# A change to a kernel

A Trainium2 kernel in raw Bass. Each change is traced through the code before it is run; then its result is given, and at the end why.

## The inputs

From the reference program:

~~~python
kernel_name = 'mk_sandwich_d1_jaxref_r8_2447eb'
_drawn_inputs = setup_inputs
def setup_inputs(seed: int=0):
    np.random.seed(seed)
    _w = jnp.asarray
    def _L0_attn_setup():
        import jax, jax.numpy as jnp
        import numpy as np
        EMBED_DIM = 256
        N_HEADS = 16
        HEAD_DIM = EMBED_DIM // N_HEADS
        B, T = (2, 256)
        def rope(x, pos):
            half = HEAD_DIM // 2
            freqs = 10000.0 ** (-jnp.arange(half, dtype=jnp.float32) / half)
            theta = pos[:, None].astype(jnp.float32) * freqs[None, :]
            sin = jnp.sin(theta)[None, None, :, :]
            cos = jnp.cos(theta)[None, None, :, :]
            x1 = x[..., 0::2]
            x2 = x[..., 1::2]
            return jnp.concatenate([x1 * cos - x2 * sin, x1 * sin + x2 * cos], axis=-1)
        key = jax.random.key(seed)
        k1, k2, k3, k4, k5 = jax.random.split(key, 5)
        bound_qkv = 1.0 / np.sqrt(EMBED_DIM)
        return {'x': jax.random.normal(k1, (B, T, EMBED_DIM), dtype=jnp.float32), 'w_qkv': jax.random.uniform(k2, (3 * EMBED_DIM, EMBED_DIM), minval=-bound_qkv, maxval=bound_qkv), 'b_qkv': jax.random.uniform(k3, (3 * EMBED_DIM,), minval=-bound_qkv, maxval=bound_qkv), 'w_out': jax.random.uniform(k4, (EMBED_DIM, EMBED_DIM), minval=-bound_qkv, maxval=bound_qkv), 'b_out': jax.random.uniform(k5, (EMBED_DIM,), minval=-bound_qkv, maxval=bound_qkv)}
    _L0_attn_in = _L0_attn_setup()
    def _L0_ffn_setup():
        import jax, jax.numpy as jnp
        import numpy as np
        B, S, D, H = (4, 256, 256, 1024)
        def fwht(x):
            orig_shape = x.shape
            n = orig_shape[-1]
            x = x.reshape(-1, n)
            h = 1
            while h < n:
                xb = x.reshape(-1, n // (2 * h), 2, h)
                a = xb[:, :, 0, :]
                b = xb[:, :, 1, :]
                x = jnp.stack([a + b, a - b], axis=2).reshape(-1, n)
                h *= 2
            scale = jnp.asarray(1.0 / np.sqrt(n), dtype=x.dtype)
            return (x * scale).reshape(orig_shape)
        key = jax.random.key(seed)
        kx, k1, k2, k3 = jax.random.split(key, 4)
        x = jax.random.normal(kx, (B, S, D), dtype=jnp.float32)
        W1 = jax.random.normal(k1, (H, D), dtype=jnp.float32) * (1.0 / np.sqrt(D))
        W2 = jax.random.normal(k2, (D, H), dtype=jnp.float32) * (1.0 / np.sqrt(H))
        W3 = jax.random.normal(k3, (H, D), dtype=jnp.float32) * (1.0 / np.sqrt(D))
        return {'x': x, 'W1': W1, 'W2': W2, 'W3': W3}
    _L0_ffn_in = _L0_ffn_setup()
    _d = {'L0_attn_x': _L0_attn_in['x'], 'L0_attn_w_qkv': _L0_attn_in['w_qkv'], 'L0_attn_b_qkv': _L0_attn_in['b_qkv'], 'L0_attn_w_out': _L0_attn_in['w_out'], 'L0_attn_b_out': _L0_attn_in['b_out'], 'L0_ffn_W1': _L0_ffn_in['W1'], 'L0_ffn_W2': _L0_ffn_in['W2'], 'L0_ffn_W3': _L0_ffn_in['W3']}
    _x0 = _d['L0_attn_x']
    _d['L0_attn_x'] = jax.random.normal(jax.random.fold_in(jax.random.key(seed), 1), (4, 512, 256), dtype=_x0.dtype)
    del _x0
    return _d
def setup_inputs(seed=0):
    import zlib
    import numpy as np
    out = dict(_drawn_inputs(seed))
    spreads = {}
    factors = {}
    for name, (base, spread) in spreads.items():
        noise = np.random.default_rng([zlib.crc32(name.encode()), seed]).standard_normal(out[name].shape)
        drawn = base * np.exp(spread * noise) if base else spread * noise
        out[name] = jnp.asarray(drawn.astype(out[name].dtype))
    for name, factor in factors.items():
        out[name] = (out[name] * factor).astype(out[name].dtype)
    return out
~~~

## The kernel

This version passes the check below. Parts that the changes do not touch are left out, as marked.

~~~python
from contextlib import ExitStack
import concourse.bass as bass
from concourse import mybir
F32 = mybir.dt.float32
F32R = mybir.dt.float32r
BF16 = mybir.dt.bfloat16
ALU = mybir.AluOpType
ACT = mybir.ActivationFunctionType
AX = mybir.AxisListType
BATCHES, TOKENS, DIM, HIDDEN, HEADS = 4, 512, 256, 1024, 16
HEAD = DIM // HEADS
P = 128
TILES = TOKENS // P
CH = DIM // P
HCH = HIDDEN // P
PAIRS = HEADS // 2
GROUPS = HEADS // 4
HALF = HEAD // 2
EPS = 1e-5
X_BANK = [0, 1, 2, 5]
H_BANK = [5, 3, 5, 3]
N_BANK = [5, 7, 5, 7]
Y_BANK = [6, 4]
PV_LAG = 6
SCALE = HEAD ** -0.5
W2_SCALE = HIDDEN ** -0.5
QK_ROWS = 3 * 2 * HEAD
MAX_ROWS = 2 * HEADS
KEY_COL = [0, 512, 1024, 896]
P_COLS = 1280
UNITS = []
# ... lines 32 to 34 left out
N_SCORES = len(UNITS)
# ... lines 36 to 38 left out
N_UNITS = len(UNITS)
SCORE_NO = [sum(u[0] == "scores" for u in UNITS[:n]) for n in range(N_UNITS)]
def unit_banks(early):
    banks = [4 + n % 2 for n in range(min(early, N_UNITS))]
    order = [0, 1, 2, 3, 4, 5]
    banks += [order[n % 6] for n in range(N_UNITS - len(banks))]
    return banks[:-1] + [5]
MIX = """o0 o1 d0 d1 n0 n1 q0 l0 l1 e0 c0 o2 d2 y0 o3 s0 n2 y1 l2 d3 s1 n3 y2 v0 l3 q1 r0 y3 s2 s3 e1 c1 t0
    v1 e2 c2 q2 R0 r1 R1 w0 R2 R3 t1 q3 w1 r2 e3 c3 N0 N1 N2 t2 r3 N3 t3 H0 L0 H1 L1 H2 L2 H3 L3 u0 u1
    u2 u3""".split()
FIRST_MIX = "e0 c0 q0 e1 c1 q1 r0 q2 t0 r1 e2 c2 q3 t1 e3 c3 r2 t2 r3 t3".split()
MIX_LAST = """o0 o1 d0 d1 n0 n1 l0 l1 o2 d2 y0 s0 n2 o3 y1 l2 d3 s1 n3 y2 v0 l3 y3 s2 s3 v1 R0 R1 w0 R2 R3 w1 N0
# ... lines 51 to 54 left out
    def some(n):
        nonlocal early
        for _ in range(n):
            steps.append(("unit", next(units), 0))
            early += 1
# ... lines 60 to 78 left out
UNITS_AFTER = [(0, 0, 0), (3, 2, 0), (1, 3, 0), (4, 1, 0), (4, 0, 0), (4, 5, 0), (5, 6, 0), (4, 2, 0), (0, 0, 3)]
STEPS, EARLY_UNITS = feed_forward_steps(UNITS_AFTER)
STEPS_LAST, _ = feed_forward_steps(None)
UNIT_BANKS = unit_banks(EARLY_UNITS)
FIRST_UNIT_BANKS = [4 + n % 4 for n in range(N_UNITS - 1)] + [5]
PROBS = 10
FIRST_SELECTOR = [None, 0, 2, 9]
FIRST_TRANSFORM = [-1, -1, -1, -1, -1, 4, 8, 13]
FIRST_W2_PARTS = [14, 19]
ROOT_AFTER = 5
EARLY_SEND = (False, True)
NORMS = {"x": range(4), "y0": range(2), "y1": range(2, 4), "h0": range(2), "h1": range(2, 4),
         "z0": range(2), "z1": range(2, 4)}
LN_STEPS = {n: len(r) + 6 for n, r in NORMS.items()}
def layer_kernel(nc, x, w_qkv, b_qkv, w_out, b_out, w1, w3, w2, rope, hadamard, eye, mask, selector, out):
    ctx = ExitStack()
    with ctx:
        def sb(name, shape, dt=F32):
            return ctx.enter_context(nc.sbuf_tensor(name, shape, dt))
        def sem(name):
            return ctx.enter_context(nc.semaphore(name))
        wqkv_s = sb("wqkv_s", [P, 2, CH, 3 * DIM], F32R)
        wo_s = sb("wo_s", [P, 2, CH, DIM], F32R)
        w1_s = sb("w1_s", [P, 2, CH, HIDDEN], F32R)
        w3_s = sb("w3_s", [P, 2, CH, HIDDEN], F32R)
        w2_s = sb("w2_s", [P, 2, HCH, DIM], F32R)
        bias_s = sb("bias_s", [P, 4 * DIM], F32R)
        sixty_fourth = sb("sixty_fourth", [P, P], F32R)
        rope_t = sb("rope_t", [P, TILES, 2, 2 * HALF])
        ident = sb("ident", [P, P])
        ident_r = sb("ident_r", [P, P], F32R)
        ident_b = sb("ident_b", [P, P], BF16)
        mask_b = sb("mask_b", [P, P], BF16)
        q_t = sb("q_t", [P, PAIRS, TOKENS], F32R)
        k_t = sb("k_t", [P, HEADS, TOKENS], F32R)
        xt = q_t[:, 0:4, :].rearrange("p (s c) t -> p s c t", s=2)
        v_t = sb("v_t", [P, TILES, HEADS, 2 * HEAD])
        def arena(name, words):
            start = nc.sbuf_base
            sb(name, [P, words])
            def place(tensor, shape, dt=F32, word=0):
                words_used = 1
                for n in shape[1:]:
                    words_used *= n
                assert word + words_used <= words
                return nc.alloc_sbuf_tensor_at(tensor, shape, dt, offset=start + 4 * word)
            return place
        place = arena("attend_arena", PROBS * P_COLS)
        probs = place("probs", [P, PROBS, P_COLS])
        qk_s = place("qk_s", [P, 2, 4, TOKENS], F32R)
        qk_b = place("qk_b", [P, 2, 512], word=4096)
        rot = place("rot", [P, 2, 512], word=5120)
        rot_s = place("rot_s", [P, 512], word=6144)[:, :]
        gate = place("gate", [P, 2, TOKENS], word=6656)
        hid_s = place("hid_s", [P, 2, 2, TOKENS], F32R, word=7680)
        raw_bias = place("raw_bias", [P, 4 * DIM], word=9216)[:, :]
        bias_h = place("bias_h", [P, 4 * DIM], F32R, word=10240)[:, :]
        raw_wqkv = place("raw_wqkv", [P, CH * 3 * DIM], word=6656)[:, :]
        raw_wo = place("raw_wo", [P, CH * DIM], word=8192)[:, :]
        had = place("had", [P, P], word=11264)[:, :]
        had_s = place("had_s", [P, 2, P], F32R, word=11264 + P)
        mask_f = place("mask_f", [P, P], word=11264 + 3 * P)[:, :]
        sel = place("sel", [P, HEADS], word=11264 + 4 * P)[:, :]
        place = arena("turned_arena", 2 * CH * TOKENS)
        xt2 = place("xt2", [P, 2, CH, TOKENS], F32R)
        raw_w1 = place("raw_w1", [P, CH * HIDDEN])[:, :]
        o_t = sb("o_t", [P, GROUPS, TOKENS])
        xa = sb("xa", [P, TILES, DIM])
        xy = sb("xy", [P, 2, TILES, DIM])
        xr, y = xy[:, 0, :, :], xy[:, 1, :, :]
        raw_w2 = o_t[:, :, :].rearrange("p a b -> p (a b)")
        raw_w3 = xy[:, :, :, :].rearrange("p a b c -> p (a b c)")
        maxima = sb("maxima", [P, 2, HEADS])
        max_s = sb("max_s", [P, 2, 2, HEADS], F32R)
        recip = sb("recip", [P, 2, HEADS])
        stats = {n: sb("stats_" + n, [P, len(r), 6]) for n, r in NORMS.items()}
        nw = {n: sb("nw_" + n, [P, 6, len(r)]) for n, r in NORMS.items()}
        minus_half = sb("minus_half", [P, TILES])
        spare = sb("spare", [P, 1])
        rstd = {n: sb("rstd_" + n, [P, TILES]) for n in ("x", "y", "h", "z")}
        shift = {n: sb("shift_" + n, [P, TILES]) for n in ("x", "y", "h", "z")}
        scratch = nc.dram_tensor("qk_scratch", [2, 2 * DIM, TOKENS], F32, kind="Internal").ap()
        q_words, k_words = q_t[:, :, :].bitcast(F32), k_t[:, :, :].bitcast(F32)
        ps = ctx.enter_context(nc.psum_tensor("ps", [P, 8, 512], F32))
        names = """x_in w_qkv_in eye_in selector_in bias_in const_in w2_in w_in xr_in
            scratch_in scratch_in_late qk_in qk_in_late out_sent
            split_h split_l w2_h w2_l made_sel zeroed eyes_made half_made bias_h bias_l had_made
            transformed transformed_h transformed_l ones_made
            var_x var_y0 var_y1 var_h0 var_h1 var_z0 var_z1 ln_x ln_y0 ln_y1 ln_h0 ln_h1 ln_z0 ln_z1
            root_x root_y0 root_y1 root_h0 root_h1 root_z0 root_z1
            norm_x turned_x xt_h xt_l qk_done v_done qk_copied v_copied roped_c roped_s rotated
            turned_qk qk_h qk_l cutting scored maxed max_h max_l max_turned rows_in
            st_done exp_done masked pv_done o_copied
            turned_o recips normed turned_n on_h on_l y_done resid norm_h turned_h xt2_h xt2_l
            up_done silu_done hidden hid_h hid_l down_half down_done norm_z final""".split()
        S = {n: sem("s_" + n) for n in names}
        block = ctx.enter_context(nc.Block())
        def bank(n, cols=512):
            return ps[:, n, 0:cols]
        def triple(eng, o, lhs, rhs, first, last, skip=False):
            for n, (i, j) in enumerate(((0, 0), (0, 1), (1, 0))):
                ins = eng.matmul(o, lhs(i), rhs(j), start=first and n == 0, stop=last and n == 2,
                                 skip_group_check=skip)
            return ins
        @block.sync
        def _(sp):
            def load_x(b):
                xv = x[bass.ds(b * TOKENS, TOKENS), :].rearrange("(t p) d -> p t d", p=P)
                sp.dma_start(xa[:, :, :], xv).then_inc(S["x_in"], 16)
            def load_xr(b):
                xv = x[bass.ds(b * TOKENS, TOKENS), :].rearrange("(t p) d -> p t d", p=P)
                sp.dma_start(xr, xv).then_inc(S["xr_in"], 16)
            def pack_qk(b, early_send):
                def halves(half):
                    return slice(half * TOKENS // 2, (half + 1) * TOKENS // 2)
                def send(half):
                    for s, done in ((0, "qk_h"), (1, "qk_l")):
                        sp.wait_ge(S[done], b * TILES + (half + 1) * TILES // 2)
                        sp.dma_start(scratch[s, :, halves(half)].rearrange("(c p) t -> p c t", p=P),
                                     qk_s[:, s, :, halves(half)].bitcast(F32))\
                          .then_inc(S["scratch_in" if half == 0 else "scratch_in_late"], 16)
                def fetch_k(half):
                    c = halves(half)
                    sp.wait_ge(S["scratch_in" if half == 0 else "scratch_in_late"], b * 32 + 32)
                    for j, ks in enumerate((0, 1, 0)):
                        kp = scratch[ks, DIM:2 * DIM, c].rearrange("(a e p) t -> e p a t", e=2, p=HEAD)
                        for e in range(2):
                            dst = k_words[32 * j + HEAD * e:32 * j + HEAD * e + HEAD, :, c]
                            sp.dma_start(dst.rearrange("p (a e) t -> p e a t", e=2)[:, e, :, :], kp[e])\
                              .then_inc(S["qk_in" if half == 0 else "qk_in_late"], 16)
                def fetch_q(half):
                    c = halves(half)
                    for j, qs in enumerate((0, 0, 1)):
                        sp.dma_start(q_words[32 * j:32 * j + 32, :, c],
                                     scratch[qs, 0:DIM, c].rearrange("(a p) t -> p a t", p=32))\
                          .then_inc(S["qk_in" if half == 0 else "qk_in_late"], 16)
                send(0)
                fetch_k(0)
# ... lines 217 to 225 left out
            def store(b):
                for half in range(2):
                    tiles = slice(2 * half, 2 * half + 2)
                    sp.wait_ge(S["final"], b * TILES + 2 * half + 2)
                    ov = out[bass.ds(b * TOKENS + half * (TOKENS // 2), TOKENS // 2), :].rearrange("(t p) d -> p t d", p=P)
                    sp.dma_start(ov, y[:, tiles, :]).then_inc(S["out_sent"], 16)
            sp.dma_start(sel[QK_ROWS:P, :], selector).then_inc(S["selector_in"], 16)
            load_x(0)
            sp.dma_start(raw_wqkv.rearrange("p (c n) -> p c n", c=CH),
                         w_qkv.rearrange("(c p) n -> p c n", p=P)).then_inc(S["w_qkv_in"], 16)
            sp.dma_start(ident[:, :], eye).then_inc(S["eye_in"], 16)
            sp.dma_start(raw_bias[:, 0:3 * DIM], b_qkv.partition_broadcast(P)).then_inc(S["bias_in"], 16)
            sp.dma_start(raw_bias[:, 3 * DIM:], b_out.partition_broadcast(P)).then_inc(S["bias_in"], 16)
# ... lines 239 to 241 left out
            sp.dma_start(rope_t[:, :, :, :].rearrange("p t a b -> p t (a b)"),
                         rope.rearrange("(t p) a -> p t a", p=P)).then_inc(S["const_in"], 16)
            sp.dma_start(mask_f, mask).then_inc(S["const_in"], 16)
            for w, raw in ((w_out, raw_wo), (w1, raw_w1), (w3, raw_w3)):
                sp.dma_start(raw.rearrange("p (c n) -> p c n", c=CH), w.rearrange("(c p) n -> p c n", p=P))\
                  .then_inc(S["w_in"], 16)
            sp.wait_ge(S["zeroed"], 2)
            pack_qk(0, EARLY_SEND[0])
            load_x(1)
            sp.wait_ge(S["split_l"], 4)
            load_xr(0)
            pack_qk(1, EARLY_SEND[1])
# ... lines 254 to 265 left out
        def _(pe):
            def turn_x(b, t):
                pe.wait_ge(S["norm_x"], b * TILES + t + 1)
                for c in range(CH):
                    ins = pe.transpose(ps[:, X_BANK[t], c * P:c * P + P], xa[:, t, c * P:c * P + P], ident[:, :])
                ins.then_inc(S["turned_x"], 1)
            def qkv(b, t):
                if t == 0:
# ... lines 274 to 288 left out
            def turn_qk(b, t):
                pe.wait_ge(S["rotated"], b * TILES + t + 1)
                if t >= 1:
                    pe.wait_ge(S["qk_l"], b * TILES + t)
                for c in range(4):
                    ins = pe.transpose(ps[:, 7, c * P:c * P + P], rot[:, t % 2, c * P:c * P + P], ident[:, :])
                ins.then_inc(S["turned_qk"], 1)
            def score_unit(b, n, banks):
                kind, qt, heads = UNITS[n]
                before = [i for i in range(n) if banks[i] == banks[n]]
                if n == 0:
                    pe.wait_ge(S["qk_in"], (b + 1) * 144)
                    pe.wait_ge(S["qk_l"], b * TILES + TILES)
                if kind == "scores" and qt == TILES // 2 and heads[0] == 0:
                    pe.wait_ge(S["qk_in_late"], (b + 1) * 144)
                if before:
                    if UNITS[before[-1]][0] == "turn":
                        pe.wait_ge(S["rows_in"], 2 * (b * TILES + UNITS[before[-1]][1] + 1))
                    else:
                        pe.wait_ge(S["maxed"], b * N_SCORES + SCORE_NO[before[-1]] + 1)
                else:
                    if banks[n] < 4:
                        pe.wait_ge(S["hidden"], b * HCH)
                o = ps[:, banks[n], :]
                if kind == "turn":
                    pe.wait_ge(S["max_l"], b * TILES + qt + 1)
                    pe.transpose(o[0:MAX_ROWS, 0:P].bitcast(F32R), max_s[:, qt % 2, :, :].rearrange("p s h -> p (s h)"),
                                 ident_r[:, :]).then_inc(S["max_turned"], 1)
                    return
                keys = (qt + 1) * P
                for i, h in enumerate(heads):
                    pe.matmul(o[:, i * keys:(i + 1) * keys], q_t[0:QK_ROWS, h // 2, qt * P:qt * P + P],
                              k_t[0:QK_ROWS, h, 0:keys], start=(i == 0), stop=False, skip_group_check=True)
                    ins = pe.matmul(o[:, (i + 1) * keys - P:(i + 1) * keys], ident_b[:, :], mask_b[:, :],
                                    start=False, stop=(i == len(heads) - 1), skip_group_check=True)
                ins.then_inc(S["scored"], 1)
            def score_t(b, h):
                if h >= 2:
                    pe.wait_ge(S["exp_done"], b * HEADS + h - 1)
                for kt in range(TILES):
                    col = 3 * (h % 2) * 512 + KEY_COL[kt]
                    n = TOKENS - kt * P
                    ins = pe.matmul(ps[:, col // 512, col % 512:col % 512 + n], k_t[:, h, kt * P:kt * P + P],
                                    q_t[:, h // 2, kt * P:TOKENS], start=(kt != 3), stop=(kt != 1), skip_group_check=True)
                ins.then_inc(S["st_done"], 1)
            def values(b, g, kt):
                if kt == 0:
                    if g == 0:
                        pe.wait_ge(S["norm_z"], b * TILES + TILES)
                    pe.wait_ge(S["masked"], b * HEADS + 4 * g + 4)
                    if g >= 2:
                        pe.wait_ge(S["o_copied"], b * GROUPS + g - 1)
                for j in range(4):
                    h = 4 * g + j
                    ins = pe.matmul(ps[32 * j:32 * j + 32, 6 + g % 2, kt * P:TOKENS], v_t[:, kt, h, :],
                                    probs[:, h % PROBS, KEY_COL[kt]:KEY_COL[kt] + TOKENS - kt * P],
                                    start=(kt == 0), stop=(kt == TILES - 1), skip_group_check=True)
                if kt == TILES - 1:
                    ins.then_inc(S["pv_done"], 1)
            def attend(b, ahead):
                pe.wait_ge(S["rows_in"], 2 * (b + 1) * TILES - 1)
                pe.wait_ge(S["maxed"], (b + 1) * N_SCORES)
                for h in range(HEADS + PV_LAG):
                    if h == 1:
# ... lines 353 to 361 left out
            def turn_o(b, t):
                if t == 0:
                    pe.wait_ge(S["o_copied"], b * GROUPS + GROUPS)
                if t >= 2:
                    pe.wait_ge(S["normed"], b * TILES + t - 1)
                for g in range(GROUPS):
                    ins = pe.transpose(ps[:, 3 + t % 2, g * P:g * P + P], o_t[:, g, t * P:t * P + P], ident[:, :])
                ins.then_inc(S["turned_o"], 1)
            def turn_n(b, t):
                pe.wait_ge(S["normed"], b * TILES + t + 1)
                if t >= 2:
                    pe.wait_ge(S["on_l"], b * TILES + t - 1)
                for c in range(CH):
                    ins = pe.transpose(ps[:, N_BANK[t], c * P:c * P + P], y[:, t, c * P:c * P + P], ident[:, :])
                ins.then_inc(S["turned_n"], 1)
            def out_product(b, t):
                pe.wait_ge(S["on_l"], b * TILES + t + 1)
                if t % 2:
                    pe.wait_ge(S["var_y%d" % (t // 2)], b * LN_STEPS["y0"] + 1)
                o = ps[:, Y_BANK[t // 2], (t % 2) * DIM:(t % 2) * DIM + DIM]
                for c in range(CH):
                    triple(pe, o, lambda s: xt2[:, s, c, t * P:t * P + P],
                           lambda s: wo_s[:, s, c, :], c == 0 and t % 2 == 0, False, skip=True)
                pe.matmul(o, sixty_fourth[:, :], bias_s[:, 3 * DIM:4 * DIM], start=False, stop=t % 2 == 1,
                          skip_group_check=True).then_inc(S["y_done"], 1)
            def turn_h(b, t):
                pe.wait_ge(S["norm_h"], b * TILES + t + 1)
                if t >= 2:
                    pe.wait_ge(S["xt2_l"], b * TILES + t - 1)
                for c in range(CH):
                    ins = pe.transpose(ps[:, H_BANK[t], c * P:c * P + P], y[:, t, c * P:c * P + P], ident[:, :])
                ins.then_inc(S["turned_h"], 1)
            def mix(b, order):
                for m in order:
                    t = int(m[1]) if m[1:].isdigit() else 0
                    if m[0] == "q":
                        qkv(b + 1, t)
                    elif m[0] == "r":
                        turn_qk(b + 1, t)
                    elif m[0] == "o":
                        turn_o(b, t)
                    elif m[0] == "n":
                        turn_n(b, t)
                    elif m[0] == "y":
                        out_product(b, t)
                    elif m[0] == "H":
                        turn_h(b, t)
                    elif m[0] == "u":
                        up(b, 0, t)
            def up(b, a, i):
                half, n = i // 2, i % 2
                if a == 0 and n == 0:
                    pe.wait_ge(S["xt2_l"], b * TILES + 2 * half + 2)
                if a >= 2 and i == 0:
                    pe.wait_ge(S["hidden"], b * HCH + a - 1)
                w, c = (w1_s, w3_s)[n], slice(half * TOKENS // 2, (half + 1) * TOKENS // 2)
                for k in range(CH):
                    ins = triple(pe, ps[:, 2 * (a % 2) + n, c], lambda s: w[:, s, k, a * P:a * P + P],
                                 lambda s: xt2[:, s, k, c], k == 0 and half == 0, k == CH - 1 and half == 1, skip=True)
                if i == 3:
                    ins.then_inc(S["up_done"], 1)
            def down(b, a, t):
                if t == 0:
                    pe.wait_ge(S["hid_l"], b * HCH + a + 1)
                ins = triple(pe, ps[:, 6 + t // 2, (t % 2) * DIM:(t % 2) * DIM + DIM],
                             lambda s: hid_s[:, a % 2, s, t * P:t * P + P], lambda s: w2_s[:, s, a, :],
                             a == 0 and t % 2 == 0, a == HCH - 1 and t % 2 == 1, skip=True)
                if a == HCH - 1 and t == TILES // 2 - 1:
                    ins.then_inc(S["down_half"], 1)
                if t == TILES - 1:
                    ins.then_inc(S["down_done"], 1)
            def feed_forward(b, steps):
                for kind, n, i in steps:
                    if kind == "up":
                        up(b, n, i)
                    elif kind == "down":
                        down(b, n, i)
                    elif kind == "unit":
                        score_unit(b + 1, n, UNIT_BANKS)
            def transform(c):
                for i in range(HCH):
                    sign = bin(i & c).count("1") % 2
                    for s in range(2):
                        ins = pe.matmul(ps[:, c // 2, (c % 2) * DIM:(c % 2) * DIM + DIM], had_s[:, sign, :],
                                        w2_s[:, s, i, :], start=(c % 2 == 0 and i == 0 and s == 0),
                                        stop=(c % 2 == 1 and i == HCH - 1 and s == 1), skip_group_check=True)
                ins.then_inc(S["transformed"], 1)
            pe.wait_ge(S["eye_in"], 16)
            for t in range(TILES):
                turn_x(0, t)
            pe.wait_ge(S["split_l"], 1)
            pe.wait_ge(S["bias_h"], 2)
            pe.wait_ge(S["bias_l"], 1)
            mix(-1, FIRST_MIX)
            pe.wait_ge(S["had_made"], 2)
            pe.wait_ge(S["w2_l"], 1)
            pe.wait_ge(S["v_copied"], TILES)
            for c in range(HCH):
                if FIRST_TRANSFORM[c] < 0:
                    transform(c)
            pe.wait_ge(S["eyes_made"], 3)
            for n in range(N_UNITS):
                score_unit(0, n, FIRST_UNIT_BANKS)
                for c in range(HCH):
                    if FIRST_TRANSFORM[c] == n:
                        transform(c)
            pe.wait_ge(S["made_sel"], 4)
            pe.wait_ge(S["ones_made"], 1)
            pe.wait_ge(S["split_l"], 4)
            pe.wait_ge(S["transformed_l"], 1)
            for b in range(BATCHES - 1):
                attend(b, True)
                mix(b, MIX)
                feed_forward(b, STEPS)
            attend(BATCHES - 1, False)
            mix(BATCHES - 1, MIX_LAST)
            feed_forward(BATCHES - 1, STEPS_LAST)
        @block.scalar
        def _(act):
            def high(b, t, turned, src, dst, done):
                act.wait_ge(S[turned], b * TILES + t + 1)
                act.activation(dst, src, ACT.Copy).then_inc(S[done], 1)
            def two(src):
                return src.rearrange("p (c n) -> p c n", n=P)
            def xt_high(b, t):
                high(b, t, "turned_x", two(ps[:, X_BANK[t], 0:DIM]), xt[:, 0, :, t * P:t * P + P], "xt_h")
            def qk_high(b, t):
                high(b, t, "turned_qk", two(ps[:, 7, :]), qk_s[:, 0, :, t * P:t * P + P], "qk_h")
            def copy_qkv(b, t):
                act.wait_ge(S["qk_done"], b * TILES + t + 1)
                if t >= 2:
                    act.wait_ge(S["roped_s"], b * TILES + t - 1)
                    act.wait_ge(S["roped_c"], b * TILES + t - 1)
                act.activation(qk_b[:, t % 2, :], bank(t % 2), ACT.Copy).then_inc(S["qk_copied"], 1)
                act.wait_ge(S["v_done"], b * TILES + t + 1)
                act.activation(v_t[:, t, :, 0:HEAD], ps[:, 2, 0:DIM].rearrange("p (h d) -> p h d", h=HEADS), ACT.Copy)\
                   .then_inc(S["v_copied"], 1)
            def exps(b, h):
                if h >= PROBS:
                    act.wait_ge(S["pv_done"], b * GROUPS + (h - PROBS) // 4 + 1)
                act.wait_ge(S["st_done"], b * HEADS + h + 1)
                src = ps[:, 3 * (h % 2):3 * (h % 2) + 3, :].rearrange("p a n -> p (a n)")[:, 0:P_COLS]
                act.activation(probs[:, h % PROBS, :], src, ACT.Exp, scale=SCALE).then_inc(S["exp_done"], 1)
            def silu(b, a):
                act.wait_ge(S["up_done"], b * HCH + a + 1)
                if a >= 2:
                    act.wait_ge(S["hid_l"], b * HCH + a - 1)
                act.activation(gate[:, a % 2, :], bank(2 * (a % 2)), ACT.Silu).then_inc(S["silu_done"], 1)
            def hid_high(b, a):
                act.wait_ge(S["hidden"], b * HCH + a + 1)
                if a >= 2:
                    act.wait_ge(S["down_done"], b * HCH + a - 1)
                act.activation(hid_s[:, a % 2, 0, :], gate[:, a % 2, :], ACT.Copy).then_inc(S["hid_h"], 1)
            def score_unit(b, n, banks):
                kind, qt, heads = UNITS[n]
                if kind == "turn":
                    act.wait_ge(S["max_turned"], b * TILES + qt + 1)
                    for first, pairs in ((0, 1), (1, PAIRS - 1)):
                        act.activation(q_t[QK_ROWS:P, first:first + pairs, qt * P:qt * P + P],
                                       ps[0:MAX_ROWS, banks[n], 0:P].unsqueeze(1).broadcast_to([MAX_ROWS, pairs, P]),
                                       ACT.Copy).then_inc(S["rows_in"], 1)
                elif heads[-1] == HEADS - 1:
                    act.wait_ge(S["maxed"], b * N_SCORES + SCORE_NO[n] + 1)
                    if qt >= 2:
                        act.wait_ge(S["max_turned"], b * TILES + qt - 1)
                    act.activation(max_s[:, qt % 2, 0, :], maxima[:, qt % 2, :], ACT.Copy).then_inc(S["max_h"], 1)
            def mix(b, order):
                for m in order:
                    t = int(m[1]) if m[1:].isdigit() else 0
                    if m[0] == "q":
                        copy_qkv(b + 1, t)
                    elif m[0] == "r":
                        qk_high(b + 1, t)
                    elif m[0] == "n":
                        high(b, t, "turned_n", two(ps[:, N_BANK[t], 0:DIM]), xt2[:, 0, :, t * P:t * P + P], "on_h")
                    elif m == "N0":
                        act.activation(spare[:, :], minus_half[:, 0:1], ACT.Silu)
                    elif m[0] == "H":
                        high(b, t, "turned_h", two(ps[:, H_BANK[t], 0:DIM]), xt2[:, 0, :, t * P:t * P + P], "xt2_h")
                    elif m == "u3":
                        silu(b, 0)
            def feed_forward(b, steps):
                for kind, n, i in steps:
                    if kind == "up" and i == 3:
                        silu(b, n)
                    elif kind == "gate":
                        hid_high(b, n)
                        if n == HCH - 1:
                            act.activation(spare[:, :], minus_half[:, 0:1], ACT.Exp)
                    elif kind == "unit":
                        score_unit(b + 1, n, UNIT_BANKS)
            def split(w, raw):
                act.activation(w[:, 0, :, :].rearrange("p c n -> p (c n)"), raw, ACT.Copy).then_inc(S["split_h"], 1)
            def select(n):
                h = slice(4 * n, 4 * n + 4)
                act.activation(k_t[QK_ROWS:P, h, :], sel[QK_ROWS:P, h].unsqueeze(2).broadcast_to([MAX_ROWS, 4, TOKENS]),
                               ACT.Copy).then_inc(S["made_sel"], 1)
            act.wait_ge(S["selector_in"], 16)
            select(0)
            act.wait_ge(S["w_qkv_in"], 16)
            split(wqkv_s, raw_wqkv)
            act.wait_ge(S["bias_in"], 32)
            act.activation(bias_h, raw_bias, ACT.Copy).then_inc(S["bias_h"], 1)
            act.activation(bias_s[0:P // 2, :], raw_bias[0:P // 2, :], ACT.Copy)
            act.wait_ge(S["eye_in"], 16)
            act.activation(sixty_fourth[:, :], ident[:, :], ACT.Identity, scale=0.0, bias=2.0 / P).then_inc(S["bias_h"], 1)
            for t in range(TILES):
                xt_high(0, t)
            act.wait_ge(S["w2_in"], 16)
            act.activation(w2_s[:, 0, :, :].rearrange("p c n -> p (c n)"), raw_w2, ACT.Copy).then_inc(S["w2_h"], 1)
            mix(-1, FIRST_MIX)
            act.wait_ge(S["w_in"], 48)
# ... lines 574 to 585 left out
            def iteration(b, order, steps):
                for h in range(HEADS):
                    exps(b, h)
                if order is MIX:
                    for t in range(TILES):
                        xt_high(b + 1, t)
                mix(b, order)
                feed_forward(b, steps)
# ... lines 594 to 598 left out
        def _(pool):
            def root(b, which):
                tiles = slice(NORMS[which][0], NORMS[which][-1] + 1)
                r, s = rstd[which[0]][:, tiles], shift[which[0]][:, tiles]
                pool.wait_ge(S["var_" + which], (b + 1) * LN_STEPS[which])
                pool.tensor_tensor(r, nw[which][:, 5, :], minus_half[:, tiles], ALU.pow)\
                    .then_inc(S["root_" + which], 1)
                pool.wait_ge(S["root_" + which], b + 1)
                pool.tensor_tensor(s, nw[which][:, 4, :], r, ALU.mult)\
                    .then_inc(S["ln_" + which], 1)
                if which[0] == "z":
                    pool.wait_ge(S["ln_" + which], 2 * b + 1)
                    pool.tensor_tensor(s, s, shift["y"][:, tiles], ALU.add).then_inc(S["ln_" + which], 1)
            def rope_products(b, t):
                pool.wait_ge(S["qk_copied"], b * TILES + t + 1)
                src = qk_b[:, t % 2, :].rearrange("p (h e i) -> p h e i", e=2, i=HALF)
                tab = rope_t[:, t, :, :].rearrange("p a (e i) -> p a e i", e=2)
                if t >= 1:
                    pool.wait_ge(S["rotated"], b * TILES + t)
                o = rot_s.rearrange("p (h e i) -> p h e i", e=2, i=HALF)
                for e in range(2):
                    ins = pool.tensor_tensor(o[:, :, e, :], src[:, :, 1 - e, :],
                                             tab[:, 1, e, :].unsqueeze(1).broadcast_to([P, 2 * HEADS, HALF]), ALU.mult)
                ins.then_inc(S["roped_s"], 1)
            def hid_low(b, a):
                pool.wait_ge(S["hid_h"], b * HCH + a + 1)
                pool.tensor_tensor(hid_s[:, a % 2, 1, :], gate[:, a % 2, :], hid_s[:, a % 2, 0, :].bitcast(F32),
                                   ALU.subtract).then_inc(S["hid_l"], 1)
            def max_low(b, n):
                kind, qt, heads = UNITS[n]
                if kind == "scores" and heads[-1] == HEADS - 1:
                    pool.wait_ge(S["max_h"], b * TILES + qt + 1)
                    pool.tensor_tensor(max_s[:, qt % 2, 1, :], maxima[:, qt % 2, :], max_s[:, qt % 2, 0, :].bitcast(F32),
                                       ALU.subtract).then_inc(S["max_l"], 1)
            def cut(b, h):
                pool.wait_ge(S["exp_done"], b * HEADS + h + 1)
                pool.sem_inc(S["cutting"], 1)
                head = probs[:, h % PROBS, :]
                v = bass.AP(tensor=head.tensor, offset=head.offset, ap=[head.ap[0], [512, 3], [1, P]])
                pool.affine_select(out=v, in_=v, compare_op=ALU.is_ge, fill=0.0, base=0,
                                   pattern=[[0, 3], [1, P]], channel_multiplier=-1)
                v = head[:, KEY_COL[3]:KEY_COL[3] + P]
                pool.affine_select(out=v, in_=v, compare_op=ALU.is_ge, fill=0.0, base=0,
                                   pattern=[[1, P]], channel_multiplier=-1).then_inc(S["masked"], 1)
            def iteration(b, order, steps):
# ... lines 644 to 652 left out
                for kind, n, i in steps:
# ... lines 654 to 657 left out
                    elif kind == "ln_z":
                        root(b, "z%d" % i)
            pool.memset(minus_half[:, :], -0.5).then_inc(S["half_made"], 1)
            pool.wait_ge(S["half_made"], 1)
            pool.memset(k_t[0:QK_ROWS, 0:HEADS // 2, :].bitcast(F32), 0.0).then_inc(S["zeroed"], 1)
            root(0, "x")
            pool.wait_ge(S["const_in"], 48)
# ... lines 665 to 667 left out
            for n, (w, raw) in enumerate(((wo_s, raw_wo), (w3_s, raw_w3))):
                pool.wait_ge(S["split_h"], n + 3)
                pool.tensor_tensor(w[:, 1, :, :].rearrange("p c n -> p (c n)"), raw,
                                   w[:, 0, :, :].rearrange("p c n -> p (c n)").bitcast(F32), ALU.subtract)\
                    .then_inc(S["split_l"], 1)
            for n in range(N_UNITS):
                max_low(0, n)
# ... lines 675 to 678 left out
        def _(dve):
            def tile_stats(which, t, src):
                dve.bn_stats(stats[which][:, t - NORMS[which][0], :], src).then_inc(S["var_" + which], 1)
            def variance(b, which):
                done, tiles, steps = S["var_" + which], len(NORMS[which]), LN_STEPS[which]
                k = [tiles]
                def link(ins, last=True):
                    k[0] += 1
                    ins.then_inc(done, 1)
                    if last:
                        dve.wait_ge(done, b * steps + k[0])
# ... lines 690 to 698 left out
                link(dve.scalar_tensor_tensor(out=var, in0=squares, scalar=1.0 / DIM, in1=spread, op0=ALU.mult, op1=ALU.add), False)
                assert k[0] == steps
            def low(b, t, ready, src, h, dst, done):
                dve.wait_ge(S[ready], b * TILES + t + 1)
                dve.tensor_tensor(dst, src, h.bitcast(F32), ALU.subtract).then_inc(S[done], 1)
            def two(src):
                return src.rearrange("p (c n) -> p c n", n=P)
            def xt_low(b, t):
                c = slice(t * P, t * P + P)
                low(b, t, "xt_h", two(ps[:, X_BANK[t], 0:DIM]), xt[:, 0, :, c], xt[:, 1, :, c], "xt_l")
            def qk_low(b, t):
                c = slice(t * P, t * P + P)
                low(b, t, "qk_h", two(ps[:, 7, :]), qk_s[:, 0, :, c], qk_s[:, 1, :, c], "qk_l")
            def rope_cos(b, t):
                dve.wait_ge(S["qk_copied"], b * TILES + t + 1)
                if t >= 2:
                    dve.wait_ge(S["turned_qk"], b * TILES + t - 1)
                dve.tensor_tensor(rot[:, t % 2, :].rearrange("p (h e) -> p h e", e=HEAD),
                                  qk_b[:, t % 2, :].rearrange("p (h e) -> p h e", e=HEAD),
                                  rope_t[:, t, 0, :].unsqueeze(1).broadcast_to([P, 2 * HEADS, HEAD]), ALU.mult)\
                   .then_inc(S["roped_c"], 1)
            def rotate(b, t):
                dve.wait_ge(S["roped_s"], b * TILES + t + 1)
                dve.wait_ge(S["roped_c"], b * TILES + t + 1)
                dve.tensor_tensor(rot[:, t % 2, :], rot[:, t % 2, :], rot_s, ALU.add).then_inc(S["rotated"], 1)
            def score_unit(b, n, banks):
                kind, qt, heads = UNITS[n]
                if kind == "turn":
                    return
                dve.wait_ge(S["scored"], b * N_SCORES + SCORE_NO[n] + 1)
                if qt >= 2 and heads[0] == 0:
                    dve.wait_ge(S["max_l"], b * TILES + qt - 1)
                keys = (qt + 1) * P
                src = ps[:, banks[n], 0:keys * len(heads)].rearrange("p (h n) -> p h n", h=len(heads))
                dve.tensor_reduce(maxima[:, qt % 2, heads[0]:heads[0] + len(heads)], src, AX.X, ALU.max)\
                   .then_inc(S["maxed"], 1)
            def copy_o(b, g):
                dve.wait_ge(S["pv_done"], b * GROUPS + g + 1)
                dve.tensor_copy(o_t[:, g, :], bank(6 + g % 2)).then_inc(S["o_copied"], 1)
            def norm_x(b):
                dve.wait_ge(S["ln_x"], b + 1)
                for t in range(TILES):
                    dve.tensor_scalar(xa[:, t, :], xa[:, t, :], rstd["x"][:, t:t + 1], shift["x"][:, t:t + 1],
                                      ALU.mult, ALU.add).then_inc(S["norm_x"], 1)
            def sums(b, t):
                if t == 0:
                    dve.wait_ge(S["xr_in"], (b + 1) * 16)
                dve.wait_ge(S["turned_o"], b * TILES + t + 1)
                src = ps[:, 3 + t % 2, :].rearrange("p (h d) -> p h d", h=HEADS)
                dve.reciprocal(recip[:, t % 2, :], src[:, :, HEAD]).then_inc(S["recips"], 1)
            def quotient(b, t):
                dve.wait_ge(S["recips"], b * TILES + t + 1)
                src = ps[:, 3 + t % 2, :].rearrange("p (h d) -> p h d", h=HEADS)
                dve.tensor_tensor(y[:, t, :].rearrange("p (h d) -> p h d", h=HEADS), src[:, :, 0:HEAD],
                                  recip[:, t % 2, :].unsqueeze(2).broadcast_to([P, HEADS, HEAD]), ALU.mult)\
                   .then_inc(S["normed"], 1)
            def projected(t):
                return ps[:, Y_BANK[t // 2], (t % 2) * DIM:(t % 2) * DIM + DIM]
            def mix(b, order):
                for m in order:
                    t = int(m[1]) if m[1:].isdigit() else 0
                    c = slice(t * P, t * P + P)
                    if m[0] == "c":
                        rope_cos(b + 1, t)
                    elif m[0] == "r":
                        rotate(b + 1, t)
                    elif m[0] == "t":
                        qk_low(b + 1, t)
                    elif m[0] == "o":
                        sums(b, t)
                    elif m[0] == "d":
                        quotient(b, t)
                    elif m[0] == "v":
                        variance(b, "y" + m[1])
                    elif m[0] == "w":
                        dve.wait_ge(S["resid"], b * TILES + 2 * t + 2)
                        tile_stats("h" + m[1], 2 * t + 1, xr[:, 2 * t + 1, :])
                        variance(b, "h" + m[1])
                    elif m[0] == "l":
                        low(b, t, "on_h", two(ps[:, N_BANK[t], 0:DIM]), xt2[:, 0, :, c], xt2[:, 1, :, c], "on_l")
                    elif m[0] == "s":
                        dve.wait_ge(S["y_done"], b * TILES + t + 1)
                        tile_stats("y%d" % (t // 2), t, projected(t))
                    elif m[0] == "R":
                        dve.wait_ge(S["ln_y%d" % (t // 2)], b + 1)
                        dve.scalar_tensor_tensor(out=xr[:, t, :], in0=projected(t), scalar=rstd["y"][:, t:t + 1],
                                                 in1=xr[:, t, :], op0=ALU.mult, op1=ALU.add).then_inc(S["resid"], 1)
                        if t % 2:
                            dve.wait_ge(S["resid"], b * TILES + t)
                            tile_stats("h%d" % (t // 2), t - 1, xr[:, t - 1, :])
                    elif m[0] == "N":
                        dve.wait_ge(S["ln_h%d" % (t // 2)], b + 1)
                        dve.tensor_scalar(y[:, t, :], xr[:, t, :], rstd["h"][:, t:t + 1], shift["h"][:, t:t + 1],
                                          ALU.mult, ALU.add).then_inc(S["norm_h"], 1)
                    elif m[0] == "L":
                        low(b, t, "xt2_h", two(ps[:, H_BANK[t], 0:DIM]), xt2[:, 0, :, c], xt2[:, 1, :, c], "xt2_l")
            def feed_forward(b, steps):
                for kind, n, i in steps:
# ... lines 797 to 810 left out
                    elif kind == "norm_z":
                        dve.wait_ge(S["ln_z%d" % (i // 2)], 2 * b + 2)
                        dve.scalar_tensor_tensor(out=y[:, i, :], in0=ps[:, 6 + i // 2, (i % 2) * DIM:(i % 2) * DIM + DIM],
                                                 scalar=rstd["z"][:, i:i + 1], in1=xr[:, i, :],
                                                 op0=ALU.mult, op1=ALU.add).then_inc(S["norm_z"], 1)
                    elif kind == "final":
                        dve.wait_ge(S["norm_z"], b * TILES + TILES + i + 1)
                        dve.tensor_scalar(y[:, i, :], y[:, i, :], shift["z"][:, i:i + 1], None, ALU.add)\
                           .then_inc(S["final"], 1)
            def layer_x(b):
                dve.wait_ge(S["x_in"], (b + 1) * 16)
                for t in range(TILES):
                    tile_stats("x", t, xa[:, t, :])
                variance(b, "x")
# ... lines 825 to 838 left out
            def split(w, raw, n):
                dve.wait_ge(S["split_h"], n)
                dve.tensor_tensor(w[:, 1, :, :].rearrange("p c n -> p (c n)"), raw,
                                  w[:, 0, :, :].rearrange("p c n -> p (c n)").bitcast(F32), ALU.subtract)\
                   .then_inc(S["split_l"], 1)
            dve.memset(k_t[0:QK_ROWS, HEADS // 2:HEADS, :].bitcast(F32), 0.0).then_inc(S["zeroed"], 1)
            dve.memset(v_t[:, :, :, HEAD:2 * HEAD], 1.0).then_inc(S["ones_made"], 1)
            layer_x(0)
            split(wqkv_s, raw_wqkv, 1)
            norm_x(0)
            dve.wait_ge(S["bias_h"], 1)
            for t in range(TILES):
                xt_low(0, t)
            dve.tensor_tensor(bias_s[P // 2:P, :], raw_bias[P // 2:P, :], bias_h[P // 2:P, :].bitcast(F32), ALU.subtract)\
               .then_inc(S["bias_l"], 1)
            dve.wait_ge(S["const_in"], 48)
            dve.tensor_copy(had_s[:, 0, :], had).then_inc(S["had_made"], 1)
            dve.tensor_scalar(had_s[:, 1, :], had, -1.0, None, ALU.mult).then_inc(S["had_made"], 1)
            dve.wait_ge(S["w2_h"], 1)
            dve.tensor_tensor(w2_s[:, 1, :, :].rearrange("p c n -> p (c n)"), raw_w2,
                              w2_s[:, 0, :, :].rearrange("p c n -> p (c n)").bitcast(F32), ALU.subtract)\
               .then_inc(S["w2_l"], 1)
            mix(-1, FIRST_MIX)
            dve.tensor_copy(ident_r[:, :], ident[:, :]).then_inc(S["eyes_made"], 1)
            dve.tensor_copy(ident_b[:, :], ident[:, :]).then_inc(S["eyes_made"], 1)
            dve.tensor_copy(mask_b[:, :], mask_f).then_inc(S["eyes_made"], 1)
            split(w1_s, raw_w1, 2)
            for n in range(N_UNITS):
                score_unit(0, n, FIRST_UNIT_BANKS)
                if n == FIRST_W2_PARTS[1]:
                    dve.wait_ge(S["transformed_h"], 1)
                    dve.scalar_tensor_tensor(out=w2_s[:, 1, :, :].rearrange("p c n -> p (c n)"),
                                             in0=ps[:, 0:4, :].rearrange("p a n -> p (a n)"), scalar=W2_SCALE,
                                             in1=w2_s[:, 0, :, :].rearrange("p c n -> p (c n)").bitcast(F32),
                                             op0=ALU.mult, op1=ALU.subtract).then_inc(S["transformed_l"], 1)
            for b in range(BATCHES - 1):
                iteration(b, MIX, STEPS)
            iteration(BATCHES - 1, MIX_LAST, STEPS_LAST)
def kernel(**inputs):
    import numpy as np
    import concourse.bacc as bacc
    from concourse.bass_utils import run_bass_kernel_spmd
    nc = bacc.Bacc("TRN2", target_bir_lowering=False, num_devices=1)
    g = {k.split("L0_")[1]: np.asarray(v) for k, v in inputs.items()}
    order = np.arange(3 * DIM).reshape(3, HEADS, HALF, 2)
    order = np.concatenate([order[:2].transpose(0, 1, 3, 2).reshape(-1), order[2].reshape(-1)])
    theta = np.arange(TOKENS, dtype=np.float32)[:, None] * (
        np.float32(10000.0) ** (-np.arange(HALF, dtype=np.float32) / np.float32(HALF)))[None, :]
    cos, sin = np.cos(theta), np.sin(theta)
# ... lines 888 to 892 left out
    arrays = {
        "x": g["attn_x"].reshape(BATCHES * TOKENS, DIM),
        "w_qkv": g["attn_w_qkv"][order].T,
        "b_qkv": g["attn_b_qkv"][order],
# ... lines 897 to 908 left out
    args = [nc.dram_tensor(k, a.shape, mybir.dt.from_np(a.dtype), kind="ExternalInput").ap() for k, a in arrays.items()]
    out = nc.dram_tensor("out_0", (BATCHES * TOKENS, DIM), F32, kind="ExternalOutput").ap()
# ... lines 911 to 914 left out
~~~

## The check

Each version is built for the chip and then run in the instruction-level simulator with its race detector on. The run must end, and the outputs must be finite and agree with the reference within bounds. A version can fail by a data race, a semaphore race, a deadlock, NaN or inf, wrong values, a read of memory that it has not written, or a refusal by the build. The simulator fills memory that was never written with NaN and refuses most reads of bytes that still belong to an earlier tile.

## Change 1, to the kernel above

~~~diff
--- before.py
+++ after.py
@@ -107,8 +107,7 @@
         rope_t = sb("rope_t", [P, TILES, 2, 2 * HALF])
         ident = sb("ident", [P, P])
         ident_r = sb("ident_r", [P, P], F32R)
-        ident_b = sb("ident_b", [P, P], BF16)
-        mask_b = sb("mask_b", [P, P], BF16)
+        mask_row = sb("mask_row", [P, TOKENS], BF16)
         q_t = sb("q_t", [P, PAIRS, TOKENS], F32R)
         k_t = sb("k_t", [P, HEADS, TOKENS], F32R)
         xt = q_t[:, 0:4, :].rearrange("p (s c) t -> p s c t", s=2)
@@ -120,7 +119,7 @@
                 words_used = 1
                 for n in shape[1:]:
                     words_used *= n
-                assert word + words_used <= words
+                assert word + words_used // (2 if dt == BF16 else 1) <= words
                 return nc.alloc_sbuf_tensor_at(tensor, shape, dt, offset=start + 4 * word)
             return place
         place = arena("attend_arena", PROBS * P_COLS)
@@ -139,6 +138,7 @@
         had_s = place("had_s", [P, 2, P], F32R, word=11264 + P)
         mask_f = place("mask_f", [P, P], word=11264 + 3 * P)[:, :]
         sel = place("sel", [P, HEADS], word=11264 + 4 * P)[:, :]
+        masked_scores = place("masked_scores", [P, 2, TOKENS], BF16, word=11264 + 4 * P + HEADS)
         place = arena("turned_arena", 2 * CH * TOKENS)
         xt2 = place("xt2", [P, 2, CH, TOKENS], F32R)
         raw_w1 = place("raw_w1", [P, CH * HIDDEN])[:, :]
@@ -162,7 +162,7 @@
         ps = ctx.enter_context(nc.psum_tensor("ps", [P, 8, 512], F32))
         names = """x_in w_qkv_in eye_in selector_in bias_in const_in w2_in w_in xr_in
             scratch_in scratch_in_late qk_in qk_in_late out_sent
-            split_h split_l w2_h w2_l made_sel zeroed eyes_made half_made bias_h bias_l had_made
+            split_h split_l w2_h w2_l made_sel zeroed eyes_made half_made mask_made bias_h bias_l had_made
             transformed transformed_h transformed_l ones_made
             var_x var_y0 var_y1 var_h0 var_h1 var_z0 var_z1 ln_x ln_y0 ln_y1 ln_h0 ln_h1 ln_z0 ln_z1
             root_x root_y0 root_y1 root_h0 root_h1 root_z0 root_z1
@@ -317,10 +317,9 @@
                     return
                 keys = (qt + 1) * P
                 for i, h in enumerate(heads):
-                    pe.matmul(o[:, i * keys:(i + 1) * keys], q_t[0:QK_ROWS, h // 2, qt * P:qt * P + P],
-                              k_t[0:QK_ROWS, h, 0:keys], start=(i == 0), stop=False, skip_group_check=True)
-                    ins = pe.matmul(o[:, (i + 1) * keys - P:(i + 1) * keys], ident_b[:, :], mask_b[:, :],
-                                    start=False, stop=(i == len(heads) - 1), skip_group_check=True)
+                    ins = pe.matmul(o[:, i * keys:(i + 1) * keys], q_t[0:QK_ROWS, h // 2, qt * P:qt * P + P],
+                                    k_t[0:QK_ROWS, h, 0:keys], start=(i == 0), stop=(i == len(heads) - 1),
+                                    skip_group_check=True)
                 ins.then_inc(S["scored"], 1)
             def score_t(b, h):
                 if h >= 2:
@@ -459,7 +458,7 @@
             for c in range(HCH):
                 if FIRST_TRANSFORM[c] < 0:
                     transform(c)
-            pe.wait_ge(S["eyes_made"], 3)
+            pe.wait_ge(S["eyes_made"], 1)
             for n in range(N_UNITS):
                 score_unit(0, n, FIRST_UNIT_BANKS)
                 for c in range(HCH):
@@ -729,9 +728,13 @@
                 if qt >= 2 and heads[0] == 0:
                     dve.wait_ge(S["max_l"], b * TILES + qt - 1)
                 keys = (qt + 1) * P
-                src = ps[:, banks[n], 0:keys * len(heads)].rearrange("p (h n) -> p h n", h=len(heads))
-                dve.tensor_reduce(maxima[:, qt % 2, heads[0]:heads[0] + len(heads)], src, AX.X, ALU.max)\
-                   .then_inc(S["maxed"], 1)
+                if SCORE_NO[n] >= 2:
+                    dve.wait_ge(S["maxed"], b * N_SCORES + SCORE_NO[n] - 1)
+                for i, h in enumerate(heads):
+                    ins = dve.tensor_tensor_reduce(masked_scores[:, SCORE_NO[n] % 2, i * keys:(i + 1) * keys], ps[:, banks[n], i * keys:(i + 1) * keys],
+                                                   mask_row[:, TOKENS - keys:], 1.0, -3e38, ALU.add, ALU.max,
+                                                   maxima[:, qt % 2, h:h + 1])
+                ins.then_inc(S["maxed"], 1)
             def copy_o(b, g):
                 dve.wait_ge(S["pv_done"], b * GROUPS + g + 1)
                 dve.tensor_copy(o_t[:, g, :], bank(6 + g % 2)).then_inc(S["o_copied"], 1)
@@ -860,8 +863,9 @@
                .then_inc(S["w2_l"], 1)
             mix(-1, FIRST_MIX)
             dve.tensor_copy(ident_r[:, :], ident[:, :]).then_inc(S["eyes_made"], 1)
-            dve.tensor_copy(ident_b[:, :], ident[:, :]).then_inc(S["eyes_made"], 1)
-            dve.tensor_copy(mask_b[:, :], mask_f).then_inc(S["eyes_made"], 1)
+            dve.memset(mask_row[:, 0:TOKENS - P], 0.0).then_inc(S["mask_made"], 1)
+            dve.tensor_copy(mask_row[:, TOKENS - P:], mask_f).then_inc(S["mask_made"], 1)
+            dve.wait_ge(S["mask_made"], 2)
             split(w1_s, raw_w1, 2)
             for n in range(N_UNITS):
                 score_unit(0, n, FIRST_UNIT_BANKS)
~~~

### Trace

1. Hunks in order.
 - `ident_b` and `mask_b` go; `mask_row` [128, 512] bf16 arrives.
 - `place` halves its count for BF16.
 - `masked_scores` [128, 2, 512] bf16 is put at word 11264+4*P+HEADS of the attend arena.
 - Semaphore `mask_made` is added.
 - In PE `score_unit` the mask matmul goes, and the score matmul carries `stop` and the `scored` increment.
 - PE's `eyes_made` wait falls from 3 to 1.
 - In DVE `score_unit` one `tensor_reduce` becomes a `tensor_tensor_reduce` per head, with a `maxed` wait in front.
 - The DVE setup builds `mask_row` and waits `mask_made` 2.

2. Space. The standing tensors, in bytes per partition:
 - Weights: 12288+4096+16384+16384+16384 = 65536. `bias_s` brings 69632.
 - `sixty_fourth`, `rope_t`, `ident`, `ident_r` at 512 each bring 71680; `mask_row` 1024 brings 72704.
 - `q_t` 16384, `k_t` 32768, `v_t` 8192 bring 130048.
 - The arenas, 51200 and 8192, bring 189440. `o_t` 8192, `xa` 4096, `xy` 8192 bring 209920.
 - `maxima`, `max_s`, `recip` add 512, stats and `nw` 768, the rest 148: 211348.
 The Trainium skill's SBUF page gives 224 KiB less 16 KiB of DMA scratch, about 208 KiB. The gap is about 1,500 bytes; rounding each small tensor up to 64 bytes costs about 750. It fits.

3. Placement. `masked_scores` starts at word 11264+512+16 = 11792 and takes 1024 bf16, 512 words, ending at 12304. The new assert tests 11792+512 <= 12800, which holds. `sel` occupies 11776 to 11791 and `mask_f` 11648 to 11775, so neither is touched. Among the long-lived names, only `probs` overlaps: slot 9 is words 11520 to 12799.

4. Can slot 9 of `probs` and `masked_scores` be live together? Head 9 is the only head in slot 9, as 16 heads modulo 10 reach 9 once.
 Scores first, then exp: `attend` opens with `pe.wait_ge(S["maxed"], (b + 1) * N_SCORES)`, the matmuls of `score_t` follow, and ACT's `exps` waits `st_done`. So ACT writes slot 9 only after the batch's last unit has incremented `maxed`.
 Values first, then the next batch's scores: PE reads slot 9 in `values(b, 2, kt)`, and its last matmul gives `pv_done` = 4b+3. DVE's `copy_o(b, 2)` waits that. PE's `mix` follows, with `turn_o` waiting for all four `o_copied`, and the units come later in `feed_forward`. DVE's `iteration` body is left out, but DVE score units also wait `scored`, which PE issues after `attend(b)`. The PE reads, and Pool's `cut` through `masked`, are therefore behind. Both directions are closed.

5. Reuse of the two halves of `masked_scores`. `SCORE_NO[n] % 2` alternates. Unit 0 and unit 1 take no wait; unit 2 waits `maxed` >= 1 in batch 0, which unit 0's last instruction provides; unit k waits bN+k-1, exactly the count after unit k-2. The last unit follows the same formula. Units 0 and 1 of the next batch come after the `scored` wait of step 4, which lies behind `attend`'s full `maxed` wait. Inside a unit, head i writes columns i*keys to (i+1)*keys, disjoint. The old `src` covered `0:keys * len(heads)` of one bank, so this stays at most 512 columns.

6. Only the final instruction of a unit increments `maxed`. Could ACT's `max_s` copy read an earlier head's column too soon? Each head writes its own column of `maxima`. The Trainium skill calls the VectorE queue strict FIFO, and says a next op does not start until the pipe empties. It warns that this does not make a same-engine read-after-write safe, but no later DVE instruction here reads `maxima` or `masked_scores`; the readers are ACT and Pool, which act through the semaphore of the last op. The increment marks the last instruction complete, behind earlier ones in the same FIFO.

7. WAR on `maxima`. For qt 2 and 3 the first unit still waits `max_l` at bT+qt-1, so Pool and, by `max_h` before it, ACT have read that half. That wait precedes the whole head loop.

8. Mask values. The old product with the identity added `mask_b` to the last P columns of a head. Now `mask_row[:, TOKENS - keys:]` has length keys: for qt 0 columns 384 to 511, the mask; for qt 1 128 zeros then the mask; for qt 3 384 zeros then the mask. The sums are the same. Does anyone else read the masked PSUM scores? The printed ACT unit reads `maxima` and the turned rows; probabilities come from `score_t` plus `cut`. Nobody does.

9. Accumulator. Op0 add with `mask_row`, then max seeded with -3e38, into an fp32 [P, 1] column. The bf16 elementwise output is never read. If the maximum were rounded, the same shift would enter every key of a row and cancel in softmax. Operands: one PSUM input, one SBUF input, output in SBUF. The skill allows a single PSUM tensor input, and its two-SBUF-input hang rule does not apply. Whether the builder objects to a bf16 output beside an fp32 accumulator, the Trainium skill does not say; the accumulator itself is fp32 and the operation is max.

10. PSUM bits without the mask matmul. Head 0 has `start=True` and clears the bank's bits; later heads have no start and write fresh columns, so they overwrite. `stop` falls on the last head; with a single head, start and stop coincide.

11. `mask_row` writers: memset of columns 0 to 383, copy of 384 to 511, both incrementing `mask_made`, then a wait for 2 before any unit. `mask_f` arrives under `const_in` 48, which DVE waited for before `had_s`. Its arena bytes are next overwritten by `exps`, behind `maxed`.

12. `eyes_made` now totals 1, from `ident_r`, and PE waits 1. PE no longer needs the mask. Other waiters, or other users of `ident_b`, could sit only in lines left out; the printed code has none. One more semaphore stays below the 256 on the core, of which some are reserved.

13. Weighing. The riskiest new access is `masked_scores` inside `probs` slot 9; `attend`'s `maxed` wait and the `pv_done` chain close it. What remains uncertain is the builder's acceptance of the fused reduce with its bf16 output, and whether the race check follows DVE order for unsignalled instructions. No fault was met, so a pass is forecast.

Verdict before the run: it passes the check (chance of passing: 79 in 100).

### Result

The version passed the check. It also gave the right result on a Trainium2 chip.

## Why change 1 passed

A near version failed with a data race:

~~~text
RaceCondition: Single-core race (core 0)
WRITE(masked_scores) without proper synchronization with prior op WRITE(masked_scores) which is DVE instruction #42, but this WRITE is only synchronized with DVE instructions through #40.
[cut]
~~~

From that version to this one:

~~~diff
--- before.py
+++ after.py
@@ -109,5 +109,4 @@
         ident_r = sb("ident_r", [P, P], F32R)
         mask_row = sb("mask_row", [P, TOKENS], BF16)
-        masked_scores = sb("masked_scores", [P, TOKENS], BF16)
         q_t = sb("q_t", [P, PAIRS, TOKENS], F32R)
         k_t = sb("k_t", [P, HEADS, TOKENS], F32R)
@@ -121,5 +120,5 @@
                 for n in shape[1:]:
                     words_used *= n
-                assert word + words_used <= words
+                assert word + words_used // (2 if dt == BF16 else 1) <= words
                 return nc.alloc_sbuf_tensor_at(tensor, shape, dt, offset=start + 4 * word)
             return place
@@ -140,4 +139,5 @@
         mask_f = place("mask_f", [P, P], word=11264 + 3 * P)[:, :]
         sel = place("sel", [P, HEADS], word=11264 + 4 * P)[:, :]
+        masked_scores = place("masked_scores", [P, 2, TOKENS], BF16, word=11264 + 4 * P + HEADS)
         place = arena("turned_arena", 2 * CH * TOKENS)
         xt2 = place("xt2", [P, 2, CH, TOKENS], F32R)
@@ -729,6 +729,8 @@
                     dve.wait_ge(S["max_l"], b * TILES + qt - 1)
                 keys = (qt + 1) * P
+                if SCORE_NO[n] >= 2:
+                    dve.wait_ge(S["maxed"], b * N_SCORES + SCORE_NO[n] - 1)
                 for i, h in enumerate(heads):
-                    ins = dve.tensor_tensor_reduce(masked_scores[:, 0:keys], ps[:, banks[n], i * keys:(i + 1) * keys],
+                    ins = dve.tensor_tensor_reduce(masked_scores[:, SCORE_NO[n] % 2, i * keys:(i + 1) * keys], ps[:, banks[n], i * keys:(i + 1) * keys],
                                                    mask_row[:, TOKENS - keys:], 1.0, -3e38, ALU.add, ALU.max,
                                                    maxima[:, qt % 2, h:h + 1])
~~~

The easiest place to break was the scratch that each head's `tensor_tensor_reduce` writes. Nothing reads it, but the checker still orders two DVE writes to the same bytes only through a wait or an explicit drain.

In the near version every head wrote `masked_scores[:, 0:keys]`, with no wait inside the head loop. The message fits: the later WRITE is synchronized with DVE only "through #40", while the prior WRITE is #42. The pair is likely two heads of one unit or the heads of neighbouring units; the message does not name the heads.

Here `i * keys:(i + 1) * keys` gives the heads of a unit disjoint columns, and `SCORE_NO[n] % 2` gives neighbouring units different halves. `dve.wait_ge(S["maxed"], b * N_SCORES + SCORE_NO[n] - 1)` orders unit k behind unit k-2, the last user of its half. For the first two units of a later batch, `scored` comes from PE behind `attend`'s wait for `(b + 1) * N_SCORES`. The larger buffer lies in `probs` slot 9, which that wait and the `pv_done` chain protect.

The rule for two writes on one engine comes from the message; the VectorE page measures only a read after a write.

The trace in hindsight. The forecast was right. Step 5 decided it: disjoint columns in a unit, alternating halves, and a wait on the unit two before; step 4 closed the overlay on `probs` slot 9. No step's conclusion proves false, but step 6 quotes the VectorE page only in part: the page adds that a next op that is not held starts earlier, so an empty pipe between two heads is not assured. Recounted: 11264+512+16 = 11792, 512 words to 12304, within 12800; the sum 211348 leaves about 1,500 bytes of about 208 KiB.

The result settles step 9's and step 13's doubt on the builder's acceptance of the bf16 output. It also shows that the one `maxed` increment on a unit's last instruction is enough, as step 6 argued, though the near version shows that DVE order alone does not excuse overlapping writes. Step 12 left open whether lines left out still use `ident_b`; the version built and ran, so none of them does.

To carry over. When a fused reduce on VectorE needs an elementwise output that nobody reads, check its bytes like any buffer: back-to-back writes to them need disjoint slices, or a semaphore wait or an explicit drain between them, across loop trips and across batches.
